# A change to a kernel

A Trainium2 kernel in raw Bass. Each change is traced through the code before it is run; then its result is given, and at the end why.

## The inputs

From the reference program:

~~~python
kernel_name = 'mk_flamingo_gated_d1_seqx_r8_055a3b'
~~~

The reference program's inputs, by name, type and shape:

~~~text
x: float32 [4, 256, 256]
ctx_2048: float32 [4, 256, 256]
g_xattn: float32 [1]
g_ffn: float32 [1]
L0_xattn_ln_w: float32 [256]
L0_xattn_ln_b: float32 [256]
L0_xattn_wq: float32 [2048, 256]
L0_xattn_wq_scale: float32 []
L0_xattn_q_in_scale: float32 [256]
L0_xattn_wqx: float32 [2048, 256]
L0_xattn_wqx_scale: float32 []
L0_xattn_qx_in_scale: float32 [256]
L0_xattn_wk: float32 [1024, 256]
L0_xattn_wk_scale: float32 []
L0_xattn_k_in_scale: float32 [256]
L0_xattn_wv: float32 [1024, 256]
L0_xattn_wv_scale: float32 []
L0_xattn_v_in_scale: float32 [256]
L0_xattn_w_kv_x: float32 [2048, 256]
L0_xattn_qln_w: float32 [128]
L0_xattn_qln_b: float32 [128]
L0_xattn_kln_w: float32 [128]
L0_xattn_kln_b: float32 [128]
L0_xattn_qxln_w: float32 [128]
L0_xattn_qxln_b: float32 [128]
L0_xattn_kxln_w: float32 [128]
L0_xattn_kxln_b: float32 [128]
L0_xattn_wproj: float32 [256, 4096]
L0_xattn_proj_w_scale: float32 []
L0_xattn_proj_in_scale: float32 []
L0_xattn_proj_smooth: float32 [4096]
L0_ffn_w_gate: float32 [256, 8]
L0_ffn_w1: float32 [8, 256, 512]
L0_ffn_w3: float32 [8, 256, 512]
L0_ffn_w2: float32 [8, 512, 256]
~~~

## The kernel

This version passes the check below. Parts that the changes do not touch are left out, as marked.

~~~python
from collections import namedtuple
from contextlib import ExitStack
import concourse.bass as bass
from concourse import mybir
P = 128
F32, F32R = mybir.dt.float32, mybir.dt.float32r
BF16, F16, I16 = mybir.dt.bfloat16, mybir.dt.float16, mybir.dt.int16
ALU = mybir.AluOpType
ACT = mybir.ActivationFunctionType
AX = mybir.AxisListType.X
EPS = 1e-5
FP8_MAX = 448.0
GRID = 2.0 ** -8
CLIP = FP8_MAX * GRID
ROUND7 = 1.5 * 2.0 ** 23 * 2.0 ** 7
ROWS = 1.5 * 2.0 ** 23 * P
C_LNW, C_LNB, C_INS, C_HLN, C_SMOOTH, C_SCAL = 0, 2, 4, 12, 20, 52
N_COLS = 60
S_WQ, S_WQX, S_WK, S_WV, S_PROJ, S_PIN, S_GX, S_GF = range(8)
# ... lines 20 to 28 stand in the diff
    KT = H // P
    ST = S // P
    D = P
    G = 8
    BLK = 8 * D
    NC_C = 6
    HC = 2 * S
    es = ExitStack()
    with es:
        def sb(name, shape, dt=F32):
            return es.enter_context(nc.sbuf_tensor(name, shape, dt))
        def sem(name):
            return es.enter_context(nc.semaphore(name))
        def bank(name):
            return es.enter_context(nc.psum_tensor(name, [P, 512], F32))
# ... lines 44 to 58 left out
        x1 = spare[:].rearrange("p (t h) -> p t h", t=NT)
# ... lines 60 to 66 left out
        wp_raw = sb("wp_raw", [P, 4, H])
        wp_ring = sb("wp_ring", [P, 2, 2, 4, H], F32R)
# ... lines 69 to 72 left out
        shared = sb("shared", [P, 2 * 2 * S + 3 * HC])
        qk = shared[:, 2 * 2 * S:]
# ... lines 75 to 82 left out
        probs = shared[:, 0:2 * 2 * S].rearrange("p (s t) -> p s t", s=2)
        pt_hi = sb("pt_hi", [P, ST * 2, S], F32R)
        pt_lo = sb("pt_lo", [P, ST * 2, S], F32R)
        y_bf = sb("y_bf", [P, 2, 2 * S], BF16)
        y16 = sb("y16", [P, 2, 2 * S], F16)
        cq = sb("cq", [P, 2, 2, 2 * S], F32R)
# ... lines 89 to 93 left out
        cols_loaded = sem("cols_loaded")
        x_loaded = [sem(f"x_loaded_{c}") for c in range(3)]
        ctx_loaded = [sem(f"ctx_loaded_{c}") for c in range(3)]
        w_loaded, wp_loaded = sem("w_loaded"), sem("wp_loaded")
        consts_ready, ln_stats, ln_chain, ln_rstd = sem("consts_ready"), sem("ln_stats"), sem("ln_chain"), sem("ln_rstd")
        z_ready, zt_done = sem("z_ready"), sem("zt_done")
        xq_y, xq_clip, xq_grid, xq_ready = sem("xq_y"), sem("xq_clip"), sem("xq_grid"), sem("xq_ready")
        first_centred = sem("first_centred")
        ln_shift_part, ln_shift = sem("ln_shift_part"), sem("ln_shift")
        ctx_hi_done, ctx_split = sem("ctx_hi_done"), sem("ctx_split")
        w_summed, w_centred = sem("w_summed"), sem("w_centred")
        w_hi_done, w_ready = sem("w_hi_done"), sem("w_ready")
        wp_hi_done, wp_ready = sem("wp_hi_done"), sem("wp_ready")
        pj_done, stats_ready, var_eps, rstd_ready, normq_done, normkv_done = (
            sem("pj_done"), sem("stats_ready"), sem("var_eps"), sem("rstd_ready"),
            sem("normq_done"), sem("normkv_done"))
        tq_done, aff_done, qhi_done, khi_done, ksplit_done, qsplit_done, xsplit_done = (
            sem("tq_done"), sem("aff_done"), sem("qhi_done"), sem("khi_done"), sem("ksplit_done"),
            sem("qsplit_done"), sem("xsplit_done"))
        scores_done, max_done, exp_done, rsum_ready, probs_ready = (
            sem("scores_done"), sem("max_done"), sem("exp_done"), sem("rsum_ready"), sem("probs_ready"))
        pt_done, pthi_done, ptlo_done = sem("pt_done"), sem("pthi_done"), sem("ptlo_done")
        pv_done, o_read, clip_done, grid_done, cq_done = (
            sem("pv_done"), sem("o_read"), sem("clip_done"), sem("grid_done"), sem("cq_done"))
        out_done, acc_read = sem("out_done"), sem("acc_read")
        gated, x_reloaded, x1_ready = sem("gated"), sem("x_reloaded"), sem("x1_ready")
        x1_stats, x1_mean, x1_eps, x1_rstd_ready = sem("x1_stats"), sem("x1_mean"), sem("x1_eps"), sem("x1_rstd_ready")
        xnt_turned, xnt_ready, logits_done, capped = sem("xnt_turned"), sem("xnt_ready"), sem("logits_done"), sem("capped")
        choice_chain, chosen_ready = sem("choice_chain"), sem("chosen_ready")
        act_gate, w_meaned, w_scales_ready = sem("act_gate"), sem("w_meaned"), sem("w_scales_ready")
        ones_set, inverted = sem("ones_set"), sem("inverted")
        pool_gate, sync_gate, var_eps0 = sem("pool_gate"), sem("sync_gate"), sem("var_eps0")
# ... lines 126 to 128 left out
        E = route.gate_w.shape[2]
        T_LANE, T_BEFORE = firsts[0], firsts[-1]
        xnT = [start[:, b * KT * S:(b + 1) * KT * S].rearrange("p (k t) -> p k t", k=KT) for b in range(B)]
# ... lines 132 to 157 left out
        block = es.enter_context(nc.Block())
# ... lines 159 to 162 left out
        def _(sp):
# ... lines 164 to 166 left out
            def load_w(g):
                for blk, src, at, n in ((0, wq_v, g * 2 * D, 2), (2, wq_v, g * 2 * D + 2 * G * D, 2),
                                        (4, wq_v, g * D + 4 * G * D, 1), (7, wq_v, g * D + 5 * G * D, 1),
                                        (5, wkv_v, g * D, 1), (6, wkv_v, g * D + G * D, 1)):
                    sp.dma_start(w_raw[:, :, blk * D:(blk + n) * D],
                                 src[:, :, bass.ds(at, n * D)]).then_inc(w_loaded, 16)
            def load_wp(g):
                for a in range(2):
                    sp.dma_start(wp_raw[:, 2 * a:2 * a + 2, :],
                                 wp_v[:, bass.ds(g * 2 + a * 2 * G, 2), :]).then_inc(wp_loaded, 16)
            def load_x(c):
                t = slice(*chunks[c])
                sp.dma_start(acc[:, t], x.rearrange("b (s p) h -> p (b s) h", p=P)[:, t]).then_inc(x_loaded[c], 16)
            def load_ctx(c):
                t = slice(chunks[c][0] * P, chunks[c][1] * P)
                sp.dma_start(ctx_raw[:, :, t], ctxT.rearrange("(k p) t -> p k t", p=P)[:, :, t]).then_inc(ctx_loaded[c], 16)
            load_x(0)
            sp.dma_start(col[:], cols).then_inc(cols_loaded, 16)
            sp.dma_start(ident[:], eye).then_inc(cols_loaded, 16)
# ... lines 186 to 191 left out
            load_wp(0)
            with sp.Fori(1, G) as g:
                sp.wait_ge(w_ready, g)
                sp.sem_inc(sync_gate, 1)
                load_w(g)
                sp.wait_ge(wp_ready, g)
                sp.sem_inc(sync_gate, 1)
                load_wp(g)
            sp.dma_start(route.gate_w[:], w_gate.rearrange("(k p) e -> p k e", p=P)).then_inc(route.gw_loaded, 16)
            sp.dma_start(route.table[:], tables).then_inc(route.gw_loaded, 16)
# ... lines 202 to 212 stand in the diff
                n = 2 * v + st if free is None else free
                t0 = (b * ST + st) * P
                if above(n, 0):
                    pe.wait_ge(normq_done, n)
                for typ, c0 in ((0, 0), (1, 2 * D)):
                    for i, (k, part) in enumerate(((0, 0), (0, 1), (1, 0), (1, 1))):
                        m = pe.matmul(to[:, c0:c0 + 2 * D], xq[:, typ, k, t0:t0 + P],
                                      w_ring[:, par, part, k, c0:c0 + 2 * D], start=i == 0, stop=i == 3)
                m.then_inc(pj_done, 1)
            def project_kv(v, par, b, st, to=pj_b, free=None):
# ... lines 223 to 226 left out
                for typ, c0, o0 in ((2, 4 * D, 0), (3, 7 * D, 3 * D)):
                    for i, (k, part) in enumerate(((0, 0), (0, 1), (1, 0), (1, 1))):
                        pe.matmul(to[:, o0:o0 + D], xq[:, typ, k, t0:t0 + P],
                                  w_ring[:, par, part, k, c0:c0 + D], start=i == 0, stop=i == 3)
                trio = [(k, c, part) for k in range(KT) for c, part in ((ctx_hi, 0), (ctx_hi, 1), (ctx_lo, 0))]
                for i, (k, c, part) in enumerate(trio):
                    m = pe.matmul(to[:, D:3 * D], c[:, k, t0:t0 + P], w_ring[:, par, part, k, 5 * D:7 * D],
                                  start=i == 0, stop=i == len(trio) - 1)
                m.then_inc(pj_done, 1)
            def scores(u, b, a, st):
# ... lines 237 to 244 left out
                kc = 2 * HC + a * S
                for h in range(2):
                    qc = a * HC + h * S + st * P
                    for i, (l, r) in enumerate(((qk_hi, qk_hi), (qk_hi, qk_lo), (qk_lo, qk_hi))):
                        m = pe.matmul(s_bank[st][:, h * S:(h + 1) * S], l[:, b % 2, qc:qc + P],
                                      r[:, b % 2, kc:kc + S], start=i == 0, stop=i == 2)
                m.then_inc(scores_done, 1)
            def turn_probs(u, a, st):
# ... lines 253 to 256 left out
                for kt in range(ST):
                    for h in range(2):
                        c = (kt * 2 + h) * P
                        m = pe.transpose(pt_bank[:, c:c + P], probs[:, st, h * S + kt * P:h * S + (kt + 1) * P], ident[:])
                m.then_inc(pt_done, 1)
            def turn_heads(u, b, i, to=hd_bank):
# ... lines 263 to 266 left out
                for j, blk in enumerate(((0, 1), (4, 5), (2, 3))[i]):
                    for st in range(ST):
                        c = (j * ST + st) * P
                        m = pe.transpose(to[:, c:c + P], qn[:, b % 2, st, blk * D:(blk + 1) * D], ident[:])
                m.then_inc(tq_done, 1)
            def values(u, b, a):
# ... lines 273 to 277 left out
                for i, (kt, l, r) in enumerate(trio):
# ... lines 279 to 282 left out
            def out_project(g, par, b, u, st):
# ... lines 284 to 290 left out
                for a in range(2):
                    for h in range(2):
                        for part in range(2):
                            m = pe.matmul(acc_bank[:, st * H:(st + 1) * H],
                                          cq[:, b % 2, a, h * S + st * P:h * S + (st + 1) * P],
                                          wp_ring[:, par, part, 2 * a + h, :], start=n == 0, stop=n == 7)
# ... lines 297 to 299 left out
            def turn_input(c):
# ... lines 301 to 303 left out
                for k in range(KT):
                    for j, t in enumerate(range(*chunks[c])):
                        to = t_bank[c][:, (k * 2 + j) * P:(k * 2 + j + 1) * P] if c < 2 else t_bank[k][:, j * P:(j + 1) * P]
                        m = pe.transpose(to, acc[:, t, k * P:(k + 1) * P], ident[:])
# ... lines 308 to 420 left out
            pe.wait_ge(route.gw_loaded, 32)
# ... lines 422 to 425 left out
            pe.wait_ge(route.tables_cast, 3)
# ... lines 427 to 434 left out
            pe.matmul(route.bank[:, 2 * NT * E:(2 * NT + 1) * E], route.ones[:], route.bias[:],
                      start=False, stop=True).then_inc(route.ranked, 1)
        @block.scalar
        def _(act):
# ... lines 439 to 495 left out
            act.activation(route.fgate[:], col[:, C_SCAL + S_GF:C_SCAL + S_GF + 1], ACT.Tanh).then_inc(route.f_gated, 1)
# ... lines 497 to 594 left out
            act.wait_ge(route.gw_loaded, 32)
            act.copy(route.before[:], route.table[:, T_BEFORE:T_BEFORE + P]).then_inc(route.tables_cast, 1)
# ... lines 597 to 613 left out
        def _(dve):
            def head_bc(r, n):
                return r.rearrange("p (n o) -> p n o", o=1).broadcast_to([P, n, D])
            def normalise_q(v, b, st, src=pj_a):
                dve.wait_ge(rstd_ready, 2 * v + st + 1)
                dve.tensor_tensor(qn[:, b % 2, st, 0:4 * D].rearrange("p (n d) -> p n d", d=D),
                                  src[:].rearrange("p (n d) -> p n d", d=D), head_bc(rstd[:, st, 0:4], 4),
                                  ALU.mult).then_inc(normq_done, 1)
            def normalise_kv(v, b, st, src=pj_b):
# ... lines 623 to 626 left out
                dve.tensor_tensor(v_lo[:, b, st, :], src[:, 2 * D:4 * D], v_hi[:, b, st, :].bitcast(F32),
                                  ALU.subtract).then_inc(normkv_done, 1)
            def split_heads(u, b, i):
# ... lines 630 to 636 left out
                dve.tensor_tensor(qk_lo[:, b % 2, c], qk[:, c], qk_hi[:, b % 2, c].bitcast(F32),
                                  ALU.subtract).then_inc((qsplit_done, ksplit_done, xsplit_done)[i], 1)
# ... lines 639 to 642 left out
            def row_sum(u, a, st):
                dve.wait_ge(exp_done, 4 * u + 2 * a + st + 1)
                dve.reciprocal(rsum[:, st, :], psumm[:, st, :]).then_inc(rsum_ready, 1)
            def probs_lo(u, a, st):
                dve.wait_ge(pthi_done, 4 * u + 2 * a + st + 1)
                c = slice(st * P, (st + 1) * P)
                dve.tensor_tensor(pt_lo[:, :, c], pt_bank[:].rearrange("p (n s) -> p n s", n=4),
                                  pt_hi[:, :, c].bitcast(F32), ALU.subtract).then_inc(ptlo_done, 1)
            def quantise(u, a):
# ... lines 652 to 657 left out
                dve.tensor_scalar(y16[:, a, :].bitcast(I16), y16[:, a, :].bitcast(I16), ROUND7, -ROUND7,
                                  ALU.add, ALU.add).then_inc(grid_done, 1)
            def accumulate(u, b):
# ... lines 661 to 664 left out
                else:
                    dve.tensor_tensor(a, acc_bank[:], a, ALU.add).then_inc(acc_read, 1)
            def x1_tiles(b):
# ... lines 668 to 671 left out
                for t in tiles:
                    dve.scalar_tensor_tensor(x1[:, t, :], acc[:, t, :], attn_gate[:, 0:1], x1[:, t, :],
                                             ALU.mult, ALU.add).then_inc(x1_ready, 1)
                for t in tiles:
                    dve.wait_ge(x1_ready, t + 1)
                    dve.bn_stats(x1_stat6[:, t, :], x1[:, t, :]).then_inc(x1_stats, 1)
# ... lines 678 to 680 left out
            def x1_normalise(b):
                dve.wait_ge(x1_rstd_ready, b + 1)
                for t in range(b * ST, (b + 1) * ST):
                    dve.tensor_scalar(acc[:, t, :], x1[:, t, :], x1_mv[:, t, 0:1], x1_rstd[:, t:t + 1],
                                      ALU.subtract, ALU.mult).then_inc(row_norm, 1)
            def sum_weights(g, k):
                dve.wait_ge(w_loaded, 16 * W_DMAS * (g + 1))
                dve.tensor_reduce(w_sum[:, k], w_raw[:, k, 0:NC_C * D].rearrange("p (n d) -> p n d", d=D), AX,
                                  ALU.add).then_inc(w_summed, 1)
                dve.wait_ge(w_summed, KT * g + (1 - k if g == 0 else k) + 1)
                dve.tensor_scalar(w_mean[:, k], w_sum[:, k], -1.0 / D, None, ALU.mult).then_inc(w_meaned, 1)
# ... lines 692 to 708 left out
            def row_stats(c):
                tiles = range(*chunks[c])
                dve.wait_ge(x_loaded[c], 16)
                for t in tiles:
                    dve.bn_stats(stat6[:, t, :], acc[:, t, :]).then_inc(ln_chain, 1)
# ... lines 714 to 726 left out
            def round_in(m):
                to = input_part(m)[2].bitcast(I16)
                dve.wait_ge(xq_clip, m + 1)
                dve.tensor_scalar(to, to, ROUND7, -ROUND7, ALU.add, ALU.add).then_inc(xq_grid, 1)
# ... lines 731 to 736 left out
            def ctx_rest(c):
                dve.wait_ge(ctx_hi_done, c + 1)
                t = slice(chunks[c][0] * P, chunks[c][1] * P)
                dve.tensor_tensor(ctx_lo[:, :, t], ctx_raw[:, :, t], ctx_hi[:, :, t].bitcast(F32),
                                  ALU.subtract).then_inc(ctx_split, 1)
            dve.memset(route.ones[:], 1.0).then_inc(route.tables_cast, 1)
            dve.memset(route.bias[:], (P - 1) / 2.0 / P).then_inc(route.tables_cast, 1)
# ... lines 744 to 816 left out
            dve.tensor_tensor(gate[:, 1:2], col[:, C_SCAL + S_PROJ:C_SCAL + S_PROJ + 1],
                              col[:, C_SCAL + S_PIN:C_SCAL + S_PIN + 1], ALU.mult).then_inc(gated, 1)
            dve.wait_ge(gated, 2)
            dve.tensor_tensor(attn_gate[:], gate[:, 0:1], gate[:, 1:2], ALU.mult).then_inc(gated, 1)
# ... lines 821 to 886 left out
            def link(m):
                chain[0] += 1
                m.then_inc(choice_chain, 1)
                dve.wait_ge(choice_chain, chain[0])
            def over_e(v, n):
                return v.rearrange("p (t o) -> p t o", o=1).broadcast_to([P, n, E])
            def choose(tiles, part):
                n, c = len(tiles), slice(tiles[0], tiles[-1] + 1)
                lanes = route.table[:, T_LANE:T_LANE + E].rearrange("p (o e) -> p o e", o=1).broadcast_to([P, n, E])
                dve.wait_ge(capped, part)
                for t in tiles:
                    m = dve.max(route.top[:, t, :], route.cap[:, t, :])
                link(m)
                for t in tiles:
                    m = dve.max_index(route.top_i[:, t, :], route.top[:, t, :], route.cap[:, t, :])
                link(m)
                link(dve.tensor_copy(route.top_f[:, c], route.top_i[:, c, 0:TOP]))
                for j in range(TOP):
                    m = dve.tensor_tensor(route.pick[:, j, c], lanes, over_e(route.top_f[:, c, j], n), ALU.is_equal)
                link(m)
                dve.tensor_tensor(route.chosen[:, c], route.pick[:, 0, c], route.pick[:, 1, c], ALU.add).then_inc(chosen_ready, 1)
# ... lines 908 to 918 left out
            dve.wait_ge(route.gw_loaded, 32)
            choose(range(NT - ST), 1)
            choose(range(NT - ST, NT), 2)
            dve.tensor_tensor(route.gap[:, :, 0:E], route.cap[:], over_e(route.top[:, :, 0], NT), ALU.subtract)
            dve.tensor_tensor(route.gap[:, :, E:E + TOP], route.top[:, :, 0:TOP],
                              route.top[:, :, 0:1].broadcast_to([P, NT, TOP]), ALU.subtract).then_inc(route.gap_ready, 1)
        @block.gpsimd
        def _(pool):
# ... lines 927 to 930 left out
            def power(v, st):
                n = 2 * v + st
                wait(stats_ready, n + 1)
                pool.tensor_scalar(rstd[:, st, 0:6], ssq[:, st, 0:6], EPS, 1.0, ALU.add, ALU.mult).then_inc(var_eps, 1)
                wait(var_eps, n + 1)
                pool.tensor_tensor(rstd[:, st, 0:6], rstd[:, st, 0:6], half[:, 0:6], ALU.pow).then_inc(rstd_ready, 1)
            def scale_probs(u, a, st):
                wait(rsum_ready, 4 * u + 2 * a + st + 1)
                for h in range(2):
                    c = slice(h * S, (h + 1) * S)
                    m = pool.tensor_scalar(probs[:, st, c], probs[:, st, c], rsum[:, st, h:h + 1], 1.0,
                                           ALU.mult, ALU.mult)
                m.then_inc(probs_ready, 1)
            def heads_hi(u, b, i):
                wait(aff_done, 3 * u + i + 1)
                c = slice(i // 2 * HC, (i // 2 + 1) * HC)
                pool.tensor_scalar(qk_hi[:, b % 2, c], qk[:, c], 1.0, 1.0, ALU.mult, ALU.mult).then_inc(qhi_done, 1)
            def widen(u, b, a):
# ... lines 949 to 951 left out
                pool.tensor_scalar(cq[:, b % 2, a, :], y16[:, a, :], 1.0 / GRID, 1.0, ALU.mult, ALU.mult)\
                    .then_inc(cq_done, 1)
            def x1_power(b):
                pool.wait_ge(x1_mean, (b + 1) * ST)
                r = x1_rstd[:, b * ST:(b + 1) * ST]
                pool.tensor_scalar(r, x1_mv[:, b * ST:(b + 1) * ST, 1], EPS, 1.0, ALU.add, ALU.mult).then_inc(x1_eps, 1)
                pool.wait_ge(x1_eps, b + 1)
                pool.tensor_tensor(r, r, half[:, 0:ST], ALU.pow).then_inc(x1_rstd_ready, 1)
            def wp_hi(g, par, a):
# ... lines 961 to 965 left out
                pool.tensor_scalar(wp_ring[:, par, 0, n], wp_raw[:, n], 1.0, 1.0, ALU.mult, ALU.mult).then_inc(wp_hi_done, 1)
            def wp_lo(g, par, a):
                wait(wp_hi_done, 2 * g + a + 1)
                n = slice(2 * a, 2 * a + 2)
                m = pool.tensor_tensor(wp_ring[:, par, 1, n], wp_raw[:, n], wp_ring[:, par, 0, n].bitcast(F32),
                                       ALU.subtract)
                if a == 1:
                    m.then_inc(wp_ready, 1)
            def row_power(c):
                t = slice(*chunks[c])
                pool.wait_ge(ln_stats, c + 1)
                pool.tensor_scalar(lnr[:, t], mv[:, t, 1], 1.0 + EPS, EPS * EPS, ALU.mult, ALU.add).then_inc(var_eps0, 1)
                pool.wait_ge(var_eps0, c + 1)
                pool.tensor_tensor(lnr[:, t], lnr[:, t], half[:, t], ALU.pow).then_inc(ln_rstd, 1)
            def row_shift():
                t = slice(*chunks[2])
                pool.wait_ge(ln_rstd, 3)
                pool.tensor_tensor(ln_mr[:, t], mv[:, t, 0], lnr[:, t], ALU.mult).then_inc(ln_shift_part, 1)
                pool.wait_ge(ln_shift_part, 1)
                pool.tensor_scalar(ln_mr[:, t], ln_mr[:, t], -1.0, 1.0, ALU.mult, ALU.mult).then_inc(ln_shift, 1)
            def centre_first():
                pool.wait_ge(w_meaned, 1)
                pool.wait_ge(w_scales_ready, 1)
                for n in range(NC_C):
                    w = w_raw[:, 1, n * D:(n + 1) * D]
                    pool.tensor_scalar(w, w, w_mean[:, 1, n:n + 1], w_scale[:, 1, n:n + 1], ALU.add, ALU.mult)
                w = w_raw[:, 1, 7 * D:8 * D]
                pool.tensor_scalar(w, w, w_scale[:, 1, 7:8], 1.0, ALU.mult, ALU.mult).then_inc(first_centred, 1)
            def widen_in(m):
                _, _, y, to = input_part(m)
                pool.wait_ge(xq_grid, m + 1)
                pool.tensor_scalar(to, y.rearrange("p (k t) -> p k t", k=to.shape[1]), 1.0 / GRID, 1.0,
                                   ALU.mult, ALU.mult).then_inc(xq_ready, 1)
# ... lines 999 to 1054 left out
                    widen(u - 1, b1, 1)
                scale_probs(u, 1, 0)
                if below(u + 2):
                    power(u + 2, 1)
                if prep:
                    if b >= 2:
                        wp_lo(g + 1, 1 - par, b - 2)
            steps(step)
            scale_probs(U - 1, 1, 1)
            widen(U - 1, B - 1, 0)
            x1_power(B - 3)
# ... lines 1066 to 1072 stand in the diff
    es = ExitStack()
    with es:
        def sb(name, shape, dt=F32):
            return es.enter_context(nc.sbuf_tensor(name, shape, dt))
        def sem(name):
            return es.enter_context(nc.semaphore(name))
        def bank(name):
            return es.enter_context(nc.psum_tensor(name, [P, 512], F32))
        table, top, pick, gap = route.table, route.top, route.pick, route.gap
        w1_sb = sb("w1_sb", [P, E, KT, I])
        w3_sb = sb("w3_sb", [P, E, KT, I])
        w2_sb = sb("w2_sb", [P, E, IT, H])
        total = sb("total", [P, NT])
        rows_of = sb("rows_of", [P, E])
        pairs = sb("pairs", [P, E, E])
        end_row = sb("end_row", [P, E])
        first_row = sb("first_row", [P, E])
        passed = sb("passed", [P, SLOTS, E])
        slot_f = sb("slot_f", [P, SLOTS])
        slot_expert = sb("slot_expert", [P, SLOTS], mybir.dt.int32)
        row = sb("row", [P, NT, E])
        row_pick = sb("row_pick", [P, TOP, NT, E])
        row_f = sb("row_f", [P, TOP, NT])
        prob = sb("prob", [P, NT, E + TOP])
        row_slot = sb("row_slot", [P, TOP * NT])
        row_place = sb("row_place", [P, TOP * NT])
        at_place = sb("at_place", [P, TOP * NT, P], BF16)
        at_slot = sb("at_slot", [P, TOP * NT, SLOTS], BF16)
        id_slot = sb("id_slot", [P, 2, TOP * NT, SLOTS], BF16)
        slot_token = sb("slot_token", [P, SLOTS], mybir.dt.uint32)
        factor = sb("factor", [P, TOP, NT])
        left = sb("left", [P, 2, TOP * NT])
        factor_part = sb("factor_part", [P, 3, TOP * NT], BF16)
# ... lines 1106 to 1111 stand in the diff
        hid = sb("hid", [P, 2, I])
        hidT = sb("hidT", [P, 2, I])
        y_sb = sb("y_sb", [P, 2, H])
        h1_bank = [bank("h1_0"), bank("h1_1")]
        h3_bank = [bank("h3_0"), bank("h3_1")]
        ht_bank, xt_bank = bank("ht_bank"), bank("xt_bank")
        y_bank = [route.bank, bank("y_1")]
        e_loaded, routed, exped, ranked = sem("e_loaded"), sem("routed"), sem("exped"), route.ranked
        sloted, pool_placed = sem("sloted"), sem("pool_placed")
        slots_known = sem("slots_known")
        slot_loaded = [sem("slot_loaded_0"), sem("slot_loaded_1")]
        placed, tokens_found, tokens_known = sem("placed"), sem("tokens_found"), sem("tokens_known")
# ... lines 1124 to 1130 stand in the diff
        block = es.enter_context(nc.Block())
        QUARTER = TOP * NT // 4
        def steps(eng, step):
            for n in range(3):
                step(n, n % 2)
            with eng.Fori(0, (SLOTS - 7) // 2) as pair:
                step(2 * pair + 3, 1)
                step(2 * pair + 4, 0)
            for n in range(SLOTS - 4, SLOTS):
                step(n, n % 2)
        def least(value, n):
            return not isinstance(value, int) or value >= n
        def loads(n, par):
            return 8 * (n - par) + 16
        @block.sync
        def _(sp):
            with sp.Fori(0, E) as e:
                sp.dma_start(w1_sb[:, bass.ds(e, 1)].rearrange("p e k i -> p (e k) i"),
                             w1[bass.ds(e, 1)].rearrange("e (k p) i -> p (e k) i", p=P)).then_inc(e_loaded, 16)
                sp.dma_start(w3_sb[:, bass.ds(e, 1)].rearrange("p e k i -> p (e k) i"),
                             w3[bass.ds(e, 1)].rearrange("e (k p) i -> p (e k) i", p=P)).then_inc(e_loaded, 16)
                sp.dma_start(w2_sb[:, bass.ds(e, 1)].rearrange("p e k i -> p (e k) i"),
                             w2[bass.ds(e, 1)].rearrange("e (k p) i -> p (e k) i", p=P)).then_inc(e_loaded, 16)
# ... lines 1154 to 1162 stand in the diff
                pe.wait_ge(slot_loaded[par], loads(n, par))
                if least(n, 1):
                    pe.wait_ge(xt_ready, n)
                for k in range(KT):
                    m = pe.transpose(xt_bank[:, k * P:(k + 1) * P], xs[:, par, k * P:(k + 1) * P], ident[:])
                m.then_inc(xt_done, 1)
            def hidden(n, par):
                e = pe.value_load(slot_expert[0:1, bass.ds(n, 1)], min_val=0, max_val=E - 1)
                pe.wait_ge(e_loaded, 48 * (e + 1))
                pe.wait_ge(xt_ready, n + 1)
                if least(n, 2):
                    pe.wait_ge(hid_ready, n - 1)
                for bk, w in ((h1_bank, w1_sb), (h3_bank, w3_sb)):
                    for k in range(KT):
                        m = pe.matmul(bk[par][:], xsT[:, par, k, :],
                                      w[:, bass.ds(e, 1), k, :].rearrange("p e i -> p (e i)"), start=k == 0, stop=k == KT - 1)
                    m.then_inc(h_done, 1)
            def turn_hidden(n, par):
# ... lines 1181 to 1183 left out
                for j in range(IT):
                    m = pe.transpose(ht_bank[:, j * P:(j + 1) * P], hid[:, par, j * P:(j + 1) * P], ident[:])
                m.then_inc(ht_done, 1)
            def down(n, par):
                e = pe.value_load(slot_expert[0:1, bass.ds(n, 1)], min_val=0, max_val=E - 1)
# ... lines 1189 to 1191 left out
                for j in range(IT):
                    m = pe.matmul(y_bank[par][:, 0:H], hidT[:, par, j * P:(j + 1) * P],
                                  w2_sb[:, bass.ds(e, 1), j, :].rearrange("p e i -> p (e i)"), start=j == 0, stop=j == IT - 1)
                m.then_inc(y_done, 1)
            pe.wait_ge(pool_placed, 1)
            for n in range(TOP * NT):
                if n % QUARTER == 0:
                    pe.wait_ge(placed, n // QUARTER + 1)
                for part in range(2):
                    m = pe.matmul(y_bank[1][:, 0:SLOTS], at_place[:, n, :], id_slot[:, part, n, :],
                                  start=n == 0 and part == 0, stop=n == TOP * NT - 1 and part == 1)
            m.then_inc(tokens_found, 1)
            pe.wait_ge(weighed, 1)
            for n in range(TOP * NT):
                for part in range(3):
# ... lines 1207 to 1215 stand in the diff
                    pe.wait_ge(scales_known, 1)
                    pe.wait_ge(tokens_known, 1)
                if not isinstance(n, int) or n + 2 < SLOTS:
                    turn_rows(n + 2, par)
                if not isinstance(n, int) or n + 1 < SLOTS:
                    hidden(n + 1, 1 - par)
                turn_hidden(n, par)
                if least(n, 1):
                    down(n - 1, 1 - par)
            steps(pe, step)
            down(SLOTS - 1, 0)
        @block.scalar
        def _(act):
            act.wait_ge(route.gap_ready, 1)
# ... lines 1230 to 1237 left out
            def step(n, par):
# ... lines 1239 to 1242 left out
                if not isinstance(n, int) or n + 2 < SLOTS:
# ... lines 1244 to 1250 left out
        def _(dve):
            chain = [0]
            def link(m):
                chain[0] += 1
                m.then_inc(routed, 1)
                dve.wait_ge(routed, chain[0])
            def over_e(v, n=NT):
                return v.rearrange("p (t o) -> p t o", o=1).broadcast_to([P, n, E])
            def over_rows(v, n=NT):
                return v.rearrange("p (o e) -> p o e", o=1).broadcast_to([P, n, E])
            def over_slots(v):
                return v.rearrange("p (n o) -> p n o", o=1).broadcast_to([P, TOP * NT, SLOTS])
            dve.wait_ge(ranked, 1)
            link(dve.tensor_scalar(rows_of[:], y_bank[0][:, 2 * NT * E:(2 * NT + 1) * E], ROWS, ROWS, ALU.add, ALU.subtract))
            link(dve.tensor_tensor(pairs[:], table[:, T_BEFORE8:T_BEFORE8 + E * E].rearrange("p (e f) -> p e f", f=E),
                                   over_rows(rows_of[:], E), ALU.mult))
            link(dve.tensor_reduce(first_row[:], pairs[:], AX, ALU.add))
            link(dve.scalar_tensor_tensor(row[:], y_bank[0][:, NT * E:2 * NT * E].rearrange("p (t e) -> p t e", e=E),
                                          -(P - 1) / 2.0, over_rows(first_row[:]), ALU.add, ALU.add))
            link(dve.tensor_tensor(row_pick[:].rearrange("p j t e -> p j (t e)"), pick[:].rearrange("p j t e -> p j (t e)"),
                                   row[:].rearrange("p (o t) e -> p o (t e)", o=1).broadcast_to([P, TOP, NT * E]), ALU.mult))
            link(dve.tensor_reduce(row_f[:].rearrange("p j t -> p (j t)"), row_pick[:].rearrange("p j t e -> p (j t) e"), AX, ALU.add))
            rows = row_f[:].rearrange("p j t -> p (j t)")
            link(dve.tensor_scalar(row_slot[:], rows, ROWS, ROWS, ALU.add, ALU.subtract))
            dve.tensor_tensor(at_slot[:], table[:, T_SLOT:T_SLOT + SLOTS].rearrange("p (o s) -> p o s", o=1)
                              .broadcast_to([P, TOP * NT, SLOTS]), over_slots(row_slot[:]), ALU.is_equal).then_inc(sloted, 1)
            link(dve.tensor_tensor(row_place[:], rows, row_slot[:], ALU.subtract))
            dve.tensor_scalar(off_place[:], row_place[:], -1.0, table[:, T_ROW:T_ROW + 1], ALU.mult, ALU.add).then_inc(sloted, 1)
            for n in range(0, TOP * NT, QUARTER):
                dve.tensor_tensor(at_place[:, n:n + QUARTER, :],
                                  table[:, T_PLACE:T_PLACE + P].rearrange("p (o r) -> p o r", o=1).broadcast_to([P, QUARTER, P]),
                                  row_place[:, n:n + QUARTER].rearrange("p (n o) -> p n o", o=1).broadcast_to([P, QUARTER, P]),
                                  ALU.is_equal).then_inc(placed, 1)
            link(dve.tensor_tensor(end_row[:], first_row[:], rows_of[:], ALU.add))
            link(dve.tensor_tensor(passed[:], over_rows(end_row[:], SLOTS),
                                   table[:, T_SLOT:T_SLOT + SLOTS].rearrange("p (s o) -> p s o", o=1).broadcast_to([P, SLOTS, E]),
                                   ALU.is_le))
            dve.wait_ge(tokens_found, 1)
            dve.tensor_scalar(slot_token[:], y_bank[1][:, 0:SLOTS], table[:, T_ROW:T_ROW + 1], NT * P + (P - 1) / 2.0,
                              ALU.add, ALU.add).then_inc(tokens_known, 1)
            dve.wait_ge(exped, 1)
            dve.wait_ge(route.f_gated, 1)
            link(dve.tensor_reduce(total[:], prob[:, :, 0:E], AX, ALU.add))
            link(dve.reciprocal(total[:], total[:]))
            link(dve.tensor_scalar(total[:], total[:], route.fgate[:, 0:1], None, ALU.mult))
            link(dve.tensor_tensor(factor[:], prob[:, :, E:E + TOP].rearrange("p t j -> p j t"),
                                   total[:].rearrange("p (o t) -> p o t", o=1).broadcast_to([P, TOP, NT]), ALU.mult))
            whole = factor[:].rearrange("p j t -> p (j t)")
            link(dve.tensor_copy(factor_part[:, 0, :], whole))
            link(dve.tensor_tensor(left[:, 0, :], whole, factor_part[:, 0, :], ALU.subtract))
            link(dve.tensor_copy(factor_part[:, 1, :], left[:, 0, :]))
            link(dve.tensor_tensor(left[:, 1, :], left[:, 0, :], factor_part[:, 1, :], ALU.subtract))
            link(dve.tensor_copy(factor_part[:, 2, :], left[:, 1, :]))
            for part in range(3):
                m = dve.tensor_tensor(scale_slot[:, part], at_slot[:], over_slots(factor_part[:, part, :]), ALU.mult)
            m.then_inc(weighed, 1)
            link(dve.tensor_reduce(slot_f[:], passed[:], AX, ALU.add))
            dve.tensor_scalar(slot_expert[:], slot_f[:], float(E - 1), None, ALU.min).then_inc(slots_known, 1)
# ... lines 1309 to 1314 stand in the diff
                    dve.wait_ge(scattered, 16 * (n - 1))
                dve.tensor_scalar(y_sb[:, par, :], y_bank[par][:, 0:H], row_scale[:, bass.ds(n, 1)], None,
                                  ALU.mult).then_inc(y_copied, 1)
            def step(n, par):
                dve.wait_ge(silu_done, n + 1)
                dve.wait_ge(h_done, 2 * n + 2)
                if least(n, 2):
                    dve.wait_ge(ht_done, n - 1)
# ... lines 1323 to 1328 stand in the diff
        def _(pool):
            pool.wait_ge(sloted, 1)
            pool.tensor_tensor(id_slot[:, 0], at_slot[:], table[:, T_TILE:T_TILE + TOP * NT].rearrange("p (n o) -> p n o", o=1)
                               .broadcast_to([P, TOP * NT, SLOTS]), ALU.mult)
            pool.wait_ge(sloted, 2)
            pool.tensor_tensor(id_slot[:, 1], at_slot[:], off_place[:].rearrange("p (n o) -> p n o", o=1)
                               .broadcast_to([P, TOP * NT, SLOTS]), ALU.mult).then_inc(pool_placed, 1)
            pool.wait_ge(route.hat_stored, 32)
            pool.wait_ge(tokens_known, 1)
            def load(n, par):
                if n >= 2:
# ... lines 1340 to 1354 stand in the diff
                if n >= 1:
                    scatter(n - 1, (n - 1) % 2)
            scatter(SLOTS - 1, (SLOTS - 1) % 2)
def slot_count(tokens, experts):
    return (2 * tokens + experts * (P - 1)) // P
def block_kernel(nc, x, ctxT, wT, wkvT, wpT, cols, eye, w_gate, w1, w3, w2, tables, out):
# ... lines 1361 to 1367 stand in the diff
    with es:
        def sb(name, shape, dt=F32):
            return es.enter_context(nc.sbuf_tensor(name, shape, dt))
        acc = sb("acc", [P, T, H])
        attn_gate = sb("attn_gate", [P, 1])
        ident = sb("ident", [P, P])
        col = sb("col", [P, N_COLS])
        half = sb("half", [P, 8])
# ... lines 1376 to 1391 stand in the diff
        firsts.append(at)
        at += width
    return firsts
def tables(np, tokens, experts):
    middle = np.arange(P) - (P - 1) / 2.0
    earlier = np.tril(np.ones((experts, experts), np.float32), -1)
    flat = [np.arange(experts), earlier.ravel(), np.arange(slot_count(tokens, experts)) * P,
            np.tile(np.arange(0, tokens, P), 2) - tokens, middle]
    same = np.tile(np.concatenate(flat).astype(np.float32), (P, 1))
    return np.concatenate([same, middle.astype(np.float32)[:, None], np.triu(np.ones((P, P), np.float32), 1)], axis=1)
def kernel(**inputs):
# ... lines 1403 to 1409 left out
    def spread(v):
        return np.broadcast_to(v.reshape(1, 1), (P, 1))
    cols = np.concatenate(
# ... lines 1413 to 1415 left out
        + [spread(a[n]) for n in ("wq_scale", "wqx_scale", "wk_scale", "wv_scale", "proj_w_scale", "proj_in_scale",
                                  "g_xattn", "g_ffn")], axis=1)
    arrays = {
        "x": i["x"],
        "ctxT": i["ctx_2048"].reshape(-1, i["x"].shape[-1]).T,
        "wT": np.concatenate([a[n].T for n in ("wq", "wqx", "wk", "wv")], axis=1),
# ... lines 1422 to 1426 left out
        "w1": i["L0_ffn_w1"],
        "w3": i["L0_ffn_w3"],
        "w2": i["L0_ffn_w2"],
        "tables": tables(np, i["x"].shape[0] * i["x"].shape[1], i["L0_ffn_w1"].shape[0]),
# ... lines 1431 to 1433 left out
    args = [nc.dram_tensor(k, v.shape, mybir.dt.from_np(v.dtype), kind="ExternalInput").ap() for k, v in arrays.items()]
    out = nc.dram_tensor("out", i["x"].shape, F32, kind="ExternalOutput").ap()
# ... lines 1436 to 1438 left out
~~~

## The check

Each version is built for the chip and then run in the instruction-level simulator with its race detector on. The run must end, and the outputs must be finite and agree with the reference within bounds. A version can fail by a data race, a semaphore race, a deadlock, NaN or inf, wrong values, a read of memory that it has not written, or a refusal by the build. The simulator fills memory that was never written with NaN and refuses most reads of bytes that still belong to an earlier tile. The race detector takes semaphore waits and drains, with what follows from them, as order. Queue order serves between TensorE's matmuls and transposes, except in the row-tile case below; on another engine it does not order a compute instruction's write after an earlier compute instruction's read, whatever the distance. It also counts as data races, when nothing orders them, two engines on one PSUM bank and 32-partition quadrant, reads included; two matmuls from different row tiles of one tiling mode into one bank and quadrant; and two Pool instructions in which different Q7 cores both read or both write the same 16 partitions, the cores being counted from each operand's start partition. A wait on an engine's compute instruction covers its earlier compute instructions. Most reads of SBUF or PSUM bytes last written under another tensor's name are refused, padding included.

## Change 1, to the kernel above

~~~diff
--- before.py
+++ after.py
@@ -20,9 +20,9 @@
 CAP = 30.0
 TOP = 2
 Route = namedtuple("Route", "gate_w table ones before bias cap top top_i top_f pick chosen gap fgate bank "
-                            "gw_loaded hat_stored sums_begun tables_cast f_gated gap_ready ranked")
+                            "no_row row_cleared gw_loaded hat_stored sums_begun tables_cast f_gated gap_ready ranked")
 def attention(nc, x, ctxT, wT, wkvT, wpT, cols, eye, w_gate, tables, firsts, acc, attn_gate, ident, col, half, spare, row_norm,
-              route, x_hat, row_sum):
+              route, x_hat, out):
     B, S, H = x.shape
     T = B * S
     NT = T // P
@@ -202,11 +202,11 @@
             sp.wait_ge(w_ready, G)
             sp.dma_start(x1, x.rearrange("b (s p) h -> p (b s) h", p=P)).then_inc(x_reloaded, 16)
             sp.wait_ge(row_norm, NT)
-            hat_rows, sum_rows = (d.rearrange("(t p) h -> p t h", p=P) for d in (x_hat, row_sum))
+            hat_rows = x_hat.rearrange("(t p) h -> p t h", p=P)
             sp.dma_start(hat_rows[:, 0:NT], acc[:]).then_inc(route.hat_stored, 16)
-            sp.dma_start(hat_rows[:, NT:NT + 1], acc[:, 0:1]).then_inc(route.hat_stored, 16)
-            sp.dma_start(sum_rows[:, 0:NT], x1).then_inc(route.sums_begun, 16)
-            sp.dma_start(sum_rows[:, NT:NT + 1], x1[:, 0:1]).then_inc(route.sums_begun, 16)
+            sp.wait_ge(route.row_cleared, 1)
+            sp.dma_start(hat_rows[:, NT:NT + 1], route.no_row[:]).then_inc(route.hat_stored, 16)
+            sp.dma_start(out.rearrange("b (s p) h -> p (b s) h", p=P), x1).then_inc(route.sums_begun, 16)
         @block.tensor
         def _(pe):
             def project_q(v, par, b, st, to=pj_a, free=None):
@@ -1066,7 +1066,8 @@
             x1_power(B - 2)
             widen(U - 1, B - 1, 1)
             x1_power(B - 1)
-def experts(nc, w1, w3, w2, firsts, out, acc, ident, route, x_hat, row_sum, SLOTS):
+            pool.memset(route.no_row[:], 0.0).then_inc(route.row_cleared, 1)
+def experts(nc, w1, w3, w2, firsts, out, acc, ident, route, x_hat, SLOTS):
     NT, H = acc.shape[1:]
     E, _, I = w1.shape
     KT, IT = H // P, I // P
@@ -1106,6 +1107,19 @@
         off_place = sb("off_place", [P, TOP * NT])
         scale_slot = sb("scale_slot", [P, 3, TOP * NT, SLOTS], BF16)
         row_scale = sb("row_scale", [P, SLOTS])
+        chosen = route.chosen
+        last_start = sb("last_start", [P, E])
+        late = sb("late", [P, E])
+        in_last = sb("in_last", [P, E], BF16)
+        over = sb("over", [P, E])
+        fill_place = sb("fill_place", [P, E])
+        fill_off = sb("fill_off", [P, E])
+        fill_at_slot = sb("fill_at_slot", [P, E, SLOTS], BF16)
+        fill_id = sb("fill_id", [P, 2, E, SLOTS], BF16)
+        fill_at_place = sb("fill_at_place", [P, E, P], BF16)
+        row_out = sb("row_out", [P, SLOTS])
+        wrap = sb("wrap", [P, SLOTS])
+        slot_out = sb("slot_out", [P, SLOTS], mybir.dt.uint32)
         xs = sb("xs", [P, 2, H])
         xsT = sb("xsT", [P, 2, KT, P])
         act_h = sb("act_h", [P, 2, I])
@@ -1124,7 +1138,9 @@
         xt_done, xt_ready = sem("xt_done"), sem("xt_ready")
         h_done, silu_done, hid_ready, ht_done, ht_ready, y_done, y_copied = (
             sem("h_done"), sem("silu_done"), sem("hid_ready"), sem("ht_done"), sem("ht_ready"), sem("y_done"), sem("y_copied"))
-        stored, scattered = sem("stored"), sem("scattered")
+        scattered = sem("scattered")
+        last_known, last_ranked, fill_known, fill_found, out_known = (
+            sem("last_known"), sem("last_ranked"), sem("fill_known"), sem("fill_found"), sem("out_known"))
         weighed, scales_found, scales_known = sem("weighed"), sem("scales_found"), sem("scales_known")
         expert_gate = sem("expert_gate")
         T_LANE, T_BEFORE8, T_SLOT, T_TILE, T_PLACE, T_ROW, T_BEFORE = firsts
@@ -1154,9 +1170,6 @@
                 sp.wait_ge(e_loaded, 48 * (e + 1))
                 sp.sem_inc(expert_gate, 1)
             sp.wait_ge(scattered, 16 * SLOTS)
-            sp.dma_start(out.rearrange("b s h -> (b s) h").rearrange("(p r) h -> p (r h)", p=P),
-                         row_sum[0:NT * P].rearrange("(p r) h -> p (r h)", p=P)).then_inc(stored, 16)
-            sp.wait_ge(stored, 16)
         @block.tensor
         def _(pe):
             def turn_rows(n, par):
@@ -1207,9 +1220,21 @@
                     m = pe.matmul(y_bank[0][:, 0:SLOTS], at_place[:, n, :], scale_slot[:, part, n, :],
                                   start=n == 0 and part == 0, stop=n == TOP * NT - 1 and part == 2)
             m.then_inc(scales_found, 1)
+            def rank_last():
+                pe.wait_ge(last_known, 1)
+                pe.matmul(y_bank[1][:, SLOTS:SLOTS + E], route.before[:], in_last[:], start=True, stop=True).then_inc(last_ranked, 1)
+            def find_fill():
+                pe.wait_ge(fill_known, 1)
+                for t in range(E):
+                    for part in range(2):
+                        m = pe.matmul(y_bank[1][:, SLOTS:2 * SLOTS], fill_at_place[:, t, :], fill_id[:, part, t, :],
+                                      start=t == 0 and part == 0, stop=t == E - 1 and part == 1)
+                m.then_inc(fill_found, 1)
             pe.wait_ge(slots_known, 1)
+            rank_last()
             turn_rows(0, 0)
             hidden(0, 0)
+            find_fill()
             turn_rows(1, 1)
             def step(n, par):
                 if isinstance(n, int) and n == 0:
@@ -1309,6 +1334,36 @@
             dve.wait_ge(scales_found, 1)
             dve.tensor_copy(row_scale[:], y_bank[0][:, 0:SLOTS]).then_inc(scales_known, 1)
             dve.wait_ge(scales_known, 1)
+            def last_rows():
+                tokens = [v[:].rearrange("p t e -> p (t e)")[:, 0:E * E:E + 1] for v in (chosen, row)]
+                link(dve.tensor_scalar(last_start[:], end_row[:], -float(P), None, ALU.add))
+                dve.tensor_tensor(over[:], y_bank[0][:, 2 * NT * E:2 * NT * E + E], rows_of[:], ALU.subtract)
+                dve.tensor_tensor(fill_at_slot[:], table[:, T_SLOT:T_SLOT + SLOTS].rearrange("p (o s) -> p o s", o=1).broadcast_to([P, E, SLOTS]),
+                                  last_start[:].rearrange("p (e o) -> p e o", o=1).broadcast_to([P, E, SLOTS]), ALU.is_equal)
+                link(dve.scalar_tensor_tensor(late[:], last_start[:], -(P - 1) / 2.0, tokens[1], ALU.add, ALU.is_le))
+                dve.tensor_tensor(in_last[:], late[:], tokens[0], ALU.mult).then_inc(last_known, 1)
+            def fill_places():
+                dve.wait_ge(last_known, 1)
+                dve.wait_ge(last_ranked, 1)
+                link(dve.scalar_tensor_tensor(fill_place[:], y_bank[1][:, SLOTS:SLOTS + E], -1.0, over[:], ALU.mult, ALU.add))
+                link(dve.scalar_tensor_tensor(fill_place[:], in_last[:], float(NT * P), fill_place[:], ALU.mult, ALU.add))
+                link(dve.tensor_scalar(fill_place[:], fill_place[:], table[:, T_ROW:T_ROW + 1], (P + 1) / 2.0, ALU.add, ALU.add))
+                link(dve.tensor_scalar(fill_off[:], fill_place[:], -1.0, table[:, T_ROW:T_ROW + 1], ALU.mult, ALU.add))
+                for part, v in enumerate((table[:, T_TILE:T_TILE + E], fill_off[:])):
+                    dve.tensor_tensor(fill_id[:, part], fill_at_slot[:], v.rearrange("p (e o) -> p e o", o=1).broadcast_to([P, E, SLOTS]),
+                                      ALU.mult)
+            def fill_table():
+                for e in range(0, E, QUARTER):
+                    m = dve.tensor_tensor(fill_at_place[:, e:e + QUARTER, :],
+                                          table[:, T_PLACE:T_PLACE + P].rearrange("p (o r) -> p o r", o=1).broadcast_to([P, QUARTER, P]),
+                                          fill_place[:, e:e + QUARTER].rearrange("p (e o) -> p e o", o=1).broadcast_to([P, QUARTER, P]),
+                                          ALU.is_equal)
+                m.then_inc(fill_known, 1)
+            def out_rows_known():
+                dve.wait_ge(fill_found, 1)
+                link(dve.tensor_tensor(row_out[:], y_bank[1][:, SLOTS:2 * SLOTS], slot_token[:], ALU.add))
+                link(dve.tensor_scalar(wrap[:], row_out[:], float(NT * P), -float(NT * P), ALU.is_ge, ALU.mult))
+                dve.tensor_tensor(slot_out[:], row_out[:], wrap[:], ALU.add).then_inc(out_known, 1)
             def take_y(n, par):
                 dve.wait_ge(y_done, n + 1)
                 if least(n, 2):
@@ -1323,6 +1378,10 @@
                 dve.tensor_tensor(hid[:, par, :], h3_bank[par][:], act_h[:, par, :], ALU.mult).then_inc(hid_ready, 1)
                 if least(n, 1):
                     take_y(n - 1, 1 - par)
+            last_rows()
+            fill_places()
+            fill_table()
+            out_rows_known()
             steps(dve, step)
             take_y(SLOTS - 1, 0)
         @block.gpsimd
@@ -1340,15 +1399,17 @@
                     pool.wait_ge(xt_done, n - 1)
                 pool.indirect_dma_start(xs[:, par, :], None, x_hat,
                                         bass.IndirectOffsetOnAxis(ap=slot_token[:, n:n + 1], axis=0)).then_inc(slot_loaded[par], 16)
+            out_rows = out.rearrange("b s h -> (b s) h")
             def scatter(n, par):
                 pool.wait_ge(y_copied, n + 1)
                 if n >= 1:
                     pool.wait_ge(scattered, 16 * n)
-                pool.indirect_dma_start(row_sum, bass.IndirectOffsetOnAxis(ap=slot_token[:, n:n + 1], axis=0),
+                pool.indirect_dma_start(out_rows, bass.IndirectOffsetOnAxis(ap=slot_out[:, n:n + 1], axis=0),
                                         y_sb[:, par, :], None, compute_op=ALU.add).then_inc(scattered, 16)
             for n in range(4):
                 load(n, n % 2)
-            pool.wait_ge(route.sums_begun, 32)
+            pool.wait_ge(route.sums_begun, 16)
+            pool.wait_ge(out_known, 1)
             for n in range(SLOTS):
                 if n + 4 < SLOTS:
                     load(n + 4, n % 2)
@@ -1361,7 +1422,6 @@
     B, S, H = x.shape
     slots = slot_count(B * S, w1.shape[0])
     x_hat = nc.dram_tensor("x_hat", [B * S + P, H], F32).ap()
-    row_sum = nc.dram_tensor("row_sum", [B * S + P, H], F32).ap()
     T, E = B * S // P, w1.shape[0]
     firsts = table_columns(E, slots, TOP * T)
     es = ExitStack()
@@ -1376,16 +1436,16 @@
         spare = sb("spare", [P, T * H])
         row_norm = es.enter_context(nc.semaphore("row_norm"))
         route = Route(
-            gate_w=sb("gate_w", [P, H // P, E]), table=sb("table", [P, tables.shape[1]]), ones=sb("ones", [P, P], BF16),
+            no_row=sb("no_row", [P, 1, H]), gate_w=sb("gate_w", [P, H // P, E]), table=sb("table", [P, tables.shape[1]]), ones=sb("ones", [P, P], BF16),
             before=sb("before", [P, P], BF16), bias=sb("bias", [P, E], BF16), cap=sb("cap", [P, T, E]), top=sb("top", [P, T, 8]),
             top_i=sb("top_i", [P, T, 8], mybir.dt.uint32), top_f=sb("top_f", [P, T, TOP]), pick=sb("pick", [P, TOP, T, E]),
             chosen=sb("chosen", [P, T, E], BF16), gap=sb("gap", [P, T, E + TOP]), fgate=sb("fgate", [P, 1]),
             bank=es.enter_context(nc.psum_tensor("route_bank", [P, 512], F32)),
-            **{n: es.enter_context(nc.semaphore(n)) for n in ("gw_loaded", "hat_stored", "sums_begun", "tables_cast", "f_gated",
+            **{n: es.enter_context(nc.semaphore(n)) for n in ("row_cleared", "gw_loaded", "hat_stored", "sums_begun", "tables_cast", "f_gated",
                                                               "gap_ready", "ranked")})
         attention(nc, x, ctxT, wT, wkvT, wpT, cols, eye, w_gate, tables, firsts, acc, attn_gate, ident, col, half, spare, row_norm,
-                  route, x_hat, row_sum)
-        experts(nc, w1, w3, w2, firsts, out, acc, ident, route, x_hat, row_sum, slots)
+                  route, x_hat, out)
+        experts(nc, w1, w3, w2, firsts, out, acc, ident, route, x_hat, slots)
 def table_columns(experts, slots, rows):
     at, firsts = 0, []
     for width in (experts, experts * experts, slots, rows, P, 1, P):
~~~

### Trace

1. Hunks in order.
- `Route` gains `no_row` and `row_cleared`; `attention` takes `out` for `row_sum`.
- SP: the pad rows of `x_hat` come from `no_row`; `x1` goes to `out` in one DMA; `sums_begun` reaches 16.
- Pool: a memset of `no_row` at the end of attention.
- `experts`: small SBUF tensors from `last_start` to `slot_out`; `stored` goes, five semaphores come, and the final copy `row_sum` -> `out` goes.
- PE: `rank_last` and `find_fill` write columns of `y_bank[1]`.
- DVE: `last_rows`, `fill_places`, `fill_table`, `out_rows_known` before `steps`.
- Pool: scatter into `out_rows` with `slot_out`; waits `sums_begun` 16 and `out_known` 1.
- Outer function: `row_sum` goes, `no_row` is allocated.

2. Sizes. `k` takes 0 and 1 and `pt_bank` holds ST*2 = 4 blocks, so KT=2, H=256, ST=2, S=256. `wp_lo(..., b - 2)` covering two halves gives B=4, hence NT=8 and 1024 tokens. The new diagonal `[:, 0:E*E:E+1]` on NT*E elements, with `T_BEFORE8`, fits E=8: indices 0, 9, ..., 63, eight of them. SLOTS = (2048+1016)//128 = 23. `steps`: 0..2, then 8 pairs for 3..18, then 19..22; 23 in all. QUARTER = 4.

3. SP and `no_row`. Does the pad DMA read written bytes? Pool's `memset(...).then_inc(route.row_cleared, 1)` is met by `sp.wait_ge(route.row_cleared, 1)`. Shapes [P,1,H] agree on both sides. The two `hat_stored` DMAs total 32, and Pool waits for all 32. `x1` is read after `row_norm` reaches NT, whose normalise instructions follow the `x1` writes. The DMA view of `out` is the one used for `x`. It adds 16 to `sums_begun`, and the wait is now 16, the full count. The Trainium skill's DMA page says only the full increment means that all data landed, which holds here.

4. Can SP and Pool block each other at that wait? Pool's memset comes after its attention work, and the SP operations that work needs (weight loads) are issued earlier. Pool waits on `hat_stored` only in `experts`. No cycle. `spare` and `no_row` belong to the outer function, so the second phase does not allocate over them while the DMAs run.

5. Meaning of the padding. Old pad tokens are 1024+p, valid in `row_sum` but outside `out`. The new destination must be inside 0..1023 and unique within one scatter: the skill's DMA page says that a repeated index in an accumulating scatter lands only one addend. A duplicate between a pad and a real row could lose the real row. That is the main suspicion.

6. Arithmetic. The count bank holds count+63.5 (bias 127/256 times 128, exact in bf16). `rows_of` is the count rounded up to 128. With cl real rows in the last block, `over` = count+63.5-rows_of = cl-64.5. `row` is actual row minus 63.5. `late` tests last_start-63.5 <= row, so it marks ranks in the last block; times `chosen` it gives `in_last` for tile e and expert e. `before` is strictly upper triangular, so the matmul gives cnt, the marked tokens before r.
`fill_place` = -cnt+cl-64.5, then +1024 where marked, then +(r-63.5)+64.5. Result for an unmarked token: (cl+r-cnt)-63.5, which matches `T_PLACE` (p-63.5) at p = cl+rank. `fill_off` = r-p. Marked tokens match nothing.

7. Coverage and uniqueness. Pads are p = cl..127. Unmarked tokens in tile e number at least 128-cl, since marked ones there are at most cl, so every pad gets a token, each different and none in the last block. Example cl=5 with 2 marked in the tile: 126 unmarked take places 5..130; 5..127 match. cl=128: none match. An expert with count 0 has `over` = 63.5, so places start at 128 and nothing matches, although its `last_start` names the preceding block. Closed.

8. `find_fill` gives (128e-1024)+(r-p). Adding `slot_token` = 1024+p yields 128e+r. Real rows add 0. Wholly empty slots keep 1024+p; `wrap` subtracts 1024 and leaves p. All inside `out`. bf16: multiples of 128 up to 1024 and offsets within -128..0 are exact where matched; marked offsets may round but meet a zero factor. fp32 sums are exact. Pad values y are zero times scale zero.

9. DVE hazards. The skill's VectorE page says that the DRAIN does not make a same-engine read-after-write safe. `last_start` is linked before `fill_at_slot` and `late`; the link on `late` covers `over` and `fill_at_slot`; `in_last` is covered by `dve.wait_ge(last_known, 1)`; each in-place rewrite of `fill_place` is linked, as are `fill_off`, `row_out` and `wrap`. `slot_token` lies behind many later links.

10. `y_bank[0]`. `over` reads columns 128..135 after the scale matmuls wrote 0..22 with `start`. The PSUM page says first_mm clears bits, not data, so the counts survive, under the same tensor name. PE's next write there is `down(0, 0)` in step 1, behind `find_fill`, which waits for `fill_known` after this read.

11. `y_bank[1]`. Token columns 0..22 are read before `last_known`, so `rank_last` (23..30) does not meet that read. DVE reads after `last_ranked`; `find_fill` (23..45) starts after `fill_known`; DVE reads again after `fill_found`. Could `down(1, 1)` in step 2 overtake it? The waits in `turn_hidden` are left out, but its transpose of `hid` needs DVE's `hid_ready`, made only in `steps`, after `out_rows_known`. `down(1, 1)` lies behind that transpose.

12. Deadlock trip. DVE finishes scales and sets `last_known`; PE ranks; DVE sets `fill_known` without Pool. PE's `turn_rows(0)` needs `slot_loaded[0]` 16 from Pool's first load, which needs only `hat_stored` and `tokens_known`. `hidden(0)` needs the weights and ACT's `xt_ready`. Then `find_fill`, `turn_rows(1)`, and Pool's load 3 gets `xt_done` 2. `out_known` follows. ACT's opening lines are left out; no printed wait joins it to the new DVE part.

13. Legality. The matmuls are bf16 by bf16 into fp32 with N of 8 and 23. Each DVE instruction takes at most one PSUM input. GpSimd memset is in SBUF. `bitcast`-free uint32 input with fp32 is converted on DVE. Mid-trip scatter n=11 waits `y_copied` 12 and `scattered` 176; the last total is 16*23 = 368, matching SP's final wait, so dropping `stored` leaves `out` complete.

14. Space. The expert phase grows by about 3.6 KiB beside 96 KiB of weights; the attention phase grows by 1 KiB for `no_row`, and its total cannot be formed from the printed lines. PSUM banks are unchanged.

15. Weighing. No fault was met. The riskiest access is the accumulating scatter straight into `out`; `fill_place` makes pad rows distinct, `pool.wait_ge(route.sums_begun, 16)` and `pool.wait_ge(out_known, 1)` order it, and the `scattered` wait separates the scatters. The residual doubt is the attention space and the strided diagonal view. The forecast is a pass.

Verdict before the run: it passes the check (chance of passing: 87 in 100).

### Result

The version passed the check.

## Why change 1 passed

A near version failed with a data race:

~~~text
RaceCondition: Single-core race (core 0)
READ(over) without proper synchronization with prior op WRITE(over) which is DVE instruction #1209, but this READ is only synchronized with DVE instructions through #1208.
Prior Instruction I-11655 : DVE TensorTensor out=[dt.float32@over_set:[[8, 128], [1, 8]]] in=[dt.float32@route_bank_set+128:[[512, 128], [1, 8]], dt.float32@rows_of_set:[[8, 128], [1, 8]]] op=AluOpType.subtract 
[cut]
~~~

From that version to this one:

~~~diff
--- before.py
+++ after.py
@@ -1338,9 +1338,9 @@
                 tokens = [v[:].rearrange("p t e -> p (t e)")[:, 0:E * E:E + 1] for v in (chosen, row)]
                 link(dve.tensor_scalar(last_start[:], end_row[:], -float(P), None, ALU.add))
-                link(dve.scalar_tensor_tensor(late[:], last_start[:], -(P - 1) / 2.0, tokens[1], ALU.add, ALU.is_le))
-                dve.tensor_tensor(in_last[:], late[:], tokens[0], ALU.mult).then_inc(last_known, 1)
                 dve.tensor_tensor(over[:], y_bank[0][:, 2 * NT * E:2 * NT * E + E], rows_of[:], ALU.subtract)
                 dve.tensor_tensor(fill_at_slot[:], table[:, T_SLOT:T_SLOT + SLOTS].rearrange("p (o s) -> p o s", o=1).broadcast_to([P, E, SLOTS]),
                                   last_start[:].rearrange("p (e o) -> p e o", o=1).broadcast_to([P, E, SLOTS]), ALU.is_equal)
+                link(dve.scalar_tensor_tensor(late[:], last_start[:], -(P - 1) / 2.0, tokens[1], ALU.add, ALU.is_le))
+                dve.tensor_tensor(in_last[:], late[:], tokens[0], ALU.mult).then_inc(last_known, 1)
             def fill_places():
                 dve.wait_ge(last_known, 1)
~~~

The access that the near version broke is DVE's read of `over`. It is written by a plain `dve.tensor_tensor(over[:], ...)` with no increment of its own, and `fill_places` reads it in its first linked instruction. By the check's rule a wait on an engine's compute instruction covers its earlier compute instructions, never later ones. Here `over` and `fill_at_slot` stand before `link(dve.scalar_tensor_tensor(late[:], ...))`, so that link covers both, and `dve.wait_ge(last_known, 1)` does too.

The near version put both writes after `in_last`. The wait on `last_known` then reached only `in_last`. The message says exactly this: the write of `over` is DVE instruction #1209, while the read is synchronized only through #1208. `last_ranked` could not help, because PE's matmul had waited only for the same `last_known`. The deciding rule comes from the check and the message. The Trainium skill's VectorE page says for the chip that the DRAIN does not make a same-engine read-after-write safe; a semaphore or one intervening DVE op removes the stale read.

The scatter into `out` stays sound because pad places `cl`..127 take different tokens of tile e outside the last block, and `sums_begun` at 16 and `out_known` at 1 precede it.

The trace in hindsight. The forecast was right. Step 9 decided it: "the link on `late` covers `over` and `fill_at_slot`" is the very order that the near version lacked. Steps 5 to 8 closed the other real risk, repeated or out-of-range rows in the accumulating scatter; the recount agrees.

One number in step 14 is false: "grows by about 3.6 KiB". The new expert tensors take 176 + 368 + 736 + 2048 + 276 = 3604 bytes, about 3.5 KiB before padding. The step also gives the 1 KiB of `no_row` to the attention phase alone, although the outer function holds that tensor through both phases, as step 4 says; the expert phase thus grows by 3604 + 1024 = 4628 bytes, about 4.5 KiB.

Step 2 inferred B=4 and E=8; the message's eight columns and offset 128 support 2·NT·E = 128. Steps 11, 12 and 14 touched left-out lines. The pass settles the space and diagonal-view doubts for the build and simulator only; a chip was not run.

To carry over. When DVE instructions without their own increment are added around one that signals, check that every result read after the wait was issued at or before the signalling instruction, or is covered by a later link before its read.
